# Layer-normed rotary causal grouped-query attention, then a layer-normed int8 linear layer

A Trainium2 kernel in raw Bass, and a series of changes to it. Each change is traced through the code, then its result is given.

The kernel normalises 16 token tiles, projects values, then runs 32 steps (4 batches by 8 key/value heads) of 16 units, one unit per query tile and head. Within a step TensorE issues scores, transposes and probability-value products, ScalarE takes exponentials and high parts out of PSUM, VectorE takes maxima, low parts and normalised outputs, and the next step's three projection tiles are rotated by VectorE and gpsimd together. Float32 operands are split into a high and a low part, so that several matmuls add up to a precise product. The score banks rotate over four, the transpose banks `t_bank` over two, and `x_bank` is shared by projections, output transposes and output products. Every cross-engine hand-over is a counted semaphore, and a quantised linear layer with its own normalisation ends the kernel.

## The inputs

The reference program's inputs, by name, type and shape:

~~~text
L0_attn_x: float32 [4, 512, 256]
L0_attn_Wq: float32 [256, 2048]
L0_attn_Wk: float32 [256, 512]
L0_attn_Wv: float32 [256, 512]
L0_attn_Wo: float32 [2048, 256]
L0_ffn_weight: int8 [256, 256]
L0_ffn_w_scale: float32 [256, 1]
L0_ffn_bias: float32 [256]
~~~

## The kernel

This version passes the check below.

~~~python
import numpy as np
import concourse.bass as bass
from concourse import mybir
from contextlib import ExitStack
BATCH, SEQ, EMB = 4, 512, 256
HEADS, KV_HEADS, HEAD_DIM = 32, 8, 64
GROUP_HEADS = HEADS // KV_HEADS
LN_EPS, QUANT_EPS, QUANT_MAX = 1e-5, 1e-7, 127.0
P = 128
TOK_TILES = BATCH * SEQ // P
Q_TILES = SEQ // P
K_TILES = EMB // P
STEPS = BATCH * KV_HEADS
UNITS = Q_TILES * GROUP_HEADS
PROJ_TILES = 3
KEYS = 2
GROUP_COLS = (GROUP_HEADS + 2) * HEAD_DIM
LAG = 3
ATTEND_LAG = 2
PROJECT_AT = {0: 0, 1: 1, 4: 2}
ROTATE_AT = {3: 0, 4: 1, 7: 2}
HIGH_AT = {6: 0, 7: 1, 10: 2}
MASKED = -3.0e38
PROB_SCALE = 2.0 ** 14
VALUE_SCALE = 2.0 ** 10
EXPONENT_BITS = 0x7F800000
LEAST_SUM = 1e-30
ROUND_MAGIC = 1.5 * 2.0 ** 23
HI, LO = 0, 1
WO_STAGES = 6
WO_CHUNKS = HEADS * HEAD_DIM // (2 * P)
LN_STEPS = 5
def attention_ffn_kernel(nc: bass.Bass, x: bass.AP, w_group: bass.AP, w_value: bass.AP, w_out: bass.AP,
                         ffn_weight: bass.AP, ffn_scale: bass.AP, ffn_bias: bass.AP,
                         cos_table: bass.AP, sin_table: bass.AP, out: bass.AP):
    f32, f32r, bf16, f16 = mybir.dt.float32, mybir.dt.float32r, mybir.dt.bfloat16, mybir.dt.float16
    ALU, ACT, AX = mybir.AluOpType, mybir.ActivationFunctionType, mybir.AxisListType
    x_tiles = x.rearrange("b (i p) e -> p (b i) e", p=P)
    out_tiles = out.rearrange("b (i p) e -> p (b i) e", p=P)
    ctx = ExitStack()
    with ctx:
        def sb(name, shape, dt):
            return ctx.enter_context(nc.sbuf_tensor(name, shape, dt))
        def pb(name):
            return ctx.enter_context(nc.psum_tensor(name, [P, 512], f32))
        def sem(name):
            return ctx.enter_context(nc.semaphore(name))
        ident = sb("ident", [P, P], f32)
        ident_b = sb("ident_b", [P, P], bf16)
        mask = sb("mask", [P, P], bf16)
        zero = sb("zero", [P, 1], f32)
        ones = sb("ones", [P, P], f32)
        pow_rows = sb("pow_rows", [P, KV_HEADS], f32)
        cos = sb("cos", [P, SEQ], f32)
        sin = sb("sin", [P, SEQ], f32)
        resid = sb("resid", [P, TOK_TILES, EMB], f32)
        xT = sb("xT", [P, 2, K_TILES, TOK_TILES * P], f32r)
        value = sb("value", [P, 2, TOK_TILES, KV_HEADS * HEAD_DIM], f16)
        wo = sb("wo", [P, 2, HEADS * HEAD_DIM // P, EMB], f32r)
        wv = sb("wv", [P, 2, K_TILES, KV_HEADS * HEAD_DIM], f32r)
        wg_raw = [sb(f"wg_raw{n}", [P, K_TILES, GROUP_COLS], f32) for n in range(2)]
        wg = [sb(f"wg{n}", [P, 2, K_TILES, GROUP_COLS], f32r) for n in range(2)]
        vg = [sb(f"vg{n}", [P, 2, Q_TILES, HEAD_DIM], f16) for n in range(2)]
        qT = [sb(f"qT{n}", [P, GROUP_HEADS, SEQ], f32r) for n in range(2)]
        kT = [sb(f"kT{n}", [P, 2, SEQ], f32r) for n in range(2)]
        raw = [sb(f"raw{n}", [P, SEQ], f32)[:, :] for n in range(PROJ_TILES)]
        swp = [sb(f"swp{n}", [P, SEQ], f32)[:, :] for n in range(PROJ_TILES)]
        q_hi, q_lo = [wv[:, HI, j, :] for j in range(KEYS)], [wv[:, LO, j, :] for j in range(KEYS)]
        prob = [sb(f"prob{n}", [P, SEQ], f32) for n in range(2)]
        probT = [sb(f"probT{n}", [P, 2, SEQ], f16) for n in range(4)]
        neg_max = sb("neg_max", [P, 4], f32)
        row_sum = sb("row_sum", [P, UNITS * 2], f32)
        row_inv = sb("row_inv", [P, GROUP_HEADS], f32)
        o_norm = sb("o_norm", [P, GROUP_HEADS * HEAD_DIM], f32)
        oT = sb("oT", [P, 2, 2 * P], f32r)
        stats = sb("stats", [P, TOK_TILES, 6], f32)
        mean_var = sb("mean_var", [P, TOK_TILES, 2], f32)
        ve = sb("ve", [P, TOK_TILES], f32)
        root_t = sb("root_t", [P, TOK_TILES], f32)
        tmp = sb("tmp", [P, TOK_TILES], f32)
        rstd = sb("rstd", [P, TOK_TILES], f32)
        xn = [sb(f"xn{n}", [P, EMB], f32) for n in range(2)]
        fw_raw = sb("fw_raw", [P, K_TILES, EMB // 4], mybir.dt.int32)
        fw_b = sb("fw_b", [P, K_TILES, EMB], bf16)
        fwT = sb("fwT", [P, K_TILES, EMB], bf16)
        fscale = sb("fscale", [P, EMB], f32)
        fbias = sb("fbias", [P, EMB], f32)
        in_scale = sb("in_scale", [P, TOK_TILES], f32)
        in_inv = sb("in_inv", [P, TOK_TILES], f32)
        qi = [sb(f"qi{n}", [P, EMB], bf16) for n in range(2)]
        qiT = [sb(f"qiT{n}", [P, K_TILES, P], bf16) for n in range(2)]
        ffn16 = sb("ffn16", [P, EMB], f16)
        wo_stage = [prob[0][:, :], prob[1][:, :]] + [probT[n][:, :, :].rearrange("p a n -> p (a n)").bitcast(f32)
                                                     for n in range(4)]
        wv_abs, wv_pow, wv_inv = swp, swp[0], swp[1]
        qa, qb, scaled = raw[0][:, 0:EMB], raw[1][:, 0:EMB], swp[0][:, 0:EMB]
        xn_all = value[:, 0, :, :].bitcast(f32)
        s_bank = [pb(f"s_bank{n}") for n in range(4)]
        t_bank = [pb(f"t_bank{n}") for n in range(2)]
        o_bank = pb("o_bank")
        x_bank = pb("x_bank")
        const_zeroed, const_ready = sem("const_zeroed"), sem("const_ready")
        x_loaded, wv_loaded = sem("x_loaded"), sem("wv_loaded")
        wo_loaded = [sem(f"wo_loaded{n}") for n in range(WO_STAGES)]
        tables_loaded, ffn_loaded = sem("tables_loaded"), sem("ffn_loaded")
        wg_loaded = [sem(f"wg_loaded{n}") for n in range(2)]
        vg_loaded = [sem(f"vg_loaded{n}") for n in range(2)]
        wv_hi, wv_lo, wo_hi, wo_lo = sem("wv_hi"), sem("wv_lo"), sem("wo_hi"), sem("wo_lo")
        wg_hi, wg_lo = sem("wg_hi"), sem("wg_lo")
        stats_done, aggr_done, ln_step, root_done = sem("stats_done"), sem("aggr_done"), sem("ln_step"), sem("root_done")
        xn_ready, xn_turned, xT_hi, xT_lo = sem("xn_ready"), sem("xn_turned"), sem("xT_hi"), sem("xT_lo")
        v_done, v_hi, v_lo = sem("v_done"), sem("v_hi"), sem("v_lo")
        wv_step, wv_summed, pow_spread, pow_kept = sem("wv_step"), sem("wv_summed"), sem("pow_spread"), sem("pow_kept")
        proj_done, raw_kept = sem("proj_done"), sem("raw_kept")
        swapped = [sem(f"swapped{n}") for n in range(PROJ_TILES)]
        rope_first, rope_second, rope_done, hi_kept, lo_kept = sem("rope_first"), sem("rope_second"), sem("rope_done"), sem("hi_kept"), sem("lo_kept")
        q_placed = [sem(f"q_placed{n}") for n in range(2)]
        scores_done, max_done, exp_done = sem("scores_done"), sem("max_done"), sem("exp_done")
        turned, probT_hi, probT_lo, pv_done = sem("turned"), sem("probT_hi"), sem("probT_lo"), sem("pv_done")
        inv_done, o_normed, o_turned = sem("inv_done"), sem("o_normed"), sem("o_turned")
        oT_hi, oT_lo, wo_done, resid_added = sem("oT_hi"), sem("oT_lo"), sem("wo_done"), sem("resid_added")
        fw_cast, fw_turned, fwT_kept = sem("fw_cast"), sem("fw_turned"), sem("fwT_kept")
        amax_done, quant_step, q_ready, q_turned = sem("amax_done"), sem("quant_step"), sem("q_ready"), sem("q_turned")
        qT_kept, ffn_done, ffn_step, out_ready, stored = sem("qT_kept"), sem("ffn_done"), sem("ffn_step"), sem("out_ready"), sem("stored")
        block = ctx.enter_context(nc.Block())
        LAST = STEPS // 2 - 1
        def all_steps(eng, body):
            body(0, 0, True, False)
            body(0, 1, False, False)
            with eng.Fori(1, LAST) as it:
                body(it, 0, False, False)
                body(it, 1, False, False)
            body(LAST, 0, False, False)
            body(LAST, 1, False, True)
        def following(it, par):
            return (it, 1) if par == 0 else (it + 1, 0)
        def tile_no(it, par, j):
            return it * (2 * PROJ_TILES) + (PROJ_TILES * par + j), j, it * 2 + par
        def unit_no(it, par, u):
            return it * (2 * UNITS) + (par * UNITS + u)
        def part_no(it, par, v):
            return it * (2 * Q_TILES) + (par * Q_TILES + v)
        def query_part(it, par, v):
            if v >= 0:
                return it, par, v
            return (it - 1, 1, v + Q_TILES) if par == 0 else (it, 0, v + Q_TILES)
        def query_tile(v):
            return Q_TILES - 1 - v
        @block.sync
        def _(sp):
            for k in range(K_TILES):
                sp.dma_start(raw[k][:, :], w_value[k * P:(k + 1) * P, :]).then_inc(wv_loaded, 16)
            for b in range(BATCH):
                sp.dma_start(resid[:, b * Q_TILES:(b + 1) * Q_TILES, :],
                             x_tiles[:, b * Q_TILES:(b + 1) * Q_TILES, :]).then_inc(x_loaded, 16)
            sp.dma_start(cos[:, :], cos_table).then_inc(tables_loaded, 16)
            sp.dma_start(sin[:, :], sin_table).then_inc(tables_loaded, 16)
            sp.dma_start(fw_raw[:, :, :], ffn_weight.rearrange("(t p) k -> p t k", p=P)).then_inc(ffn_loaded, 16)
            sp.dma_start(fscale[:, :], ffn_scale.rearrange("n o -> o n").partition_broadcast(P)).then_inc(ffn_loaded, 16)
            sp.dma_start(fbias[:, :], ffn_bias.rearrange("(o n) -> o n", o=1).partition_broadcast(P)).then_inc(ffn_loaded, 16)
            for c in range(WO_CHUNKS):
                if c >= WO_STAGES:
                    sp.wait_ge(wo_lo, c - WO_STAGES + 1)
                sp.dma_start(wo_stage[c % WO_STAGES].rearrange("p (t n) -> p t n", n=EMB),
                             w_out[c * 2 * P:(c + 1) * 2 * P, :].rearrange("(t p) n -> p t n", p=P))\
                    .then_inc(wo_loaded[c % WO_STAGES], 16)
            def swap_halves(it, par, j):
                T, ring, _ = tile_no(it, par, j)
                sp.wait_ge(raw_kept, T + 1)
                for q in range(4):
                    o = q ^ 1
                    sp.dma_start(swp[ring][32 * q:32 * q + 32, :], raw[ring][32 * o:32 * o + 32, :])\
                        .then_inc(swapped[ring], 16)
            def place_queries(it, par, j):
                T, _, _ = tile_no(it, par, j)
                sp.wait_ge(lo_kept, T + 1)
                for a in range(2):
                    h = 2 * j + a
                    rows = slice(64 * a, 64 * a + 64)
                    sp.dma_start(qT[par][0:64, h, :].bitcast(f32), q_hi[j][rows, :].bitcast(f32)).then_inc(q_placed[j], 16)
                    sp.dma_start(qT[par][64:128, h, :].bitcast(f32), q_lo[j][rows, :].bitcast(f32)).then_inc(q_placed[j], 16)
            def projected(it, par):
                for j in range(PROJ_TILES):
                    swap_halves(it, par, j)
                place_queries(it, par, 0)
                place_queries(it, par, 1)
            projected(0, 0)
            def step(it, par, first, last):
                if not last:
                    projected(*following(it, par))
            all_steps(sp, step)
            for t in range(TOK_TILES):
                sp.wait_ge(out_ready, t + 1)
                sp.dma_start(out_tiles[:, t, :], resid[:, t, :]).then_inc(stored, 16)
            sp.wait_ge(stored, 16 * TOK_TILES)
        @block.gpsimd
        def _(pool):
            def load_group_weights(it, par):
                if not (isinstance(it, int) and it == 0):
                    pool.wait_ge(wg_lo, it * 2 + (par - 1))
                g = (it * 2 + par) % KV_HEADS
                nc.gpsimd.dma_start(wg_raw[par][:, :, :],
                             w_group[bass.ds(g, 1), :, :].rearrange("o (k p) n -> p (o k) n", p=P))\
                    .then_inc(wg_loaded[par], 16)
            def load_values(it, par):
                s = it * 2 + par
                b, g = s // KV_HEADS, s % KV_HEADS
                if isinstance(s, int) and s == 0:
                    pool.wait_ge(v_lo, TOK_TILES)
                if not (isinstance(it, int) and it == 0):
                    pool.wait_ge(pv_done, unit_no(it, par, -UNITS))
                for a in (HI, LO):
                    nc.gpsimd.dma_start(vg[par][:, a, :, :], value[:, a, bass.ds(b * Q_TILES, Q_TILES),
                                                                   bass.ds(g * HEAD_DIM, HEAD_DIM)])\
                        .then_inc(vg_loaded[par], 16)
            for par in range(2):
                load_group_weights(0, par)
            nc.gpsimd.memset(ones[:, :], 1.0).then_inc(const_ready, 1)
            nc.gpsimd.memset(ident[:, :], 0.0).then_inc(const_zeroed, 1)
            nc.gpsimd.memset(ident_b[:, :], 0.0).then_inc(const_zeroed, 1)
            nc.gpsimd.memset(mask[:, :], 0.0).then_inc(const_zeroed, 1)
            nc.gpsimd.memset(zero[:, :], 0.0).then_inc(const_zeroed, 1)
            pool.wait_ge(const_zeroed, 4)
            for m in (ident, ident_b):
                nc.gpsimd.affine_select(out=m[:, :], in_=m[:, :], compare_op=ALU.not_equal, fill=1.0, base=0,
                                        pattern=[[-1, P]], channel_multiplier=1).then_inc(const_ready, 1)
            nc.gpsimd.affine_select(out=mask[:, :], in_=mask[:, :], compare_op=ALU.is_ge, fill=MASKED, base=0,
                                    pattern=[[-1, P]], channel_multiplier=1).then_inc(const_ready, 1)
            def split_group_weights(it, par):
                t = it * 2 + par
                pool.wait_ge(wg_loaded[par], it * 16 + 16)
                if not (isinstance(it, int) and it == 0):
                    pool.wait_ge(proj_done, it * 6 + (3 * par - 3))
                nc.gpsimd.tensor_tensor(wg[par][:, HI, :, :], wg_raw[par][:, :, :],
                                        zero[:, :].unsqueeze(2).broadcast_to([P, K_TILES, GROUP_COLS]),
                                        ALU.add).then_inc(wg_hi, 1)
                pool.wait_ge(wg_hi, t + 1)
                nc.gpsimd.tensor_tensor(wg[par][:, LO, :, :], wg_raw[par][:, :, :],
                                        wg[par][:, HI, :, :].bitcast(f32), ALU.subtract).then_inc(wg_lo, 1)
            for par in range(2):
                split_group_weights(0, par)
            def rotate_second(it, par, j):
                T, ring, use = tile_no(it, par, j)
                pool.wait_ge(swapped[ring], use * 64 + 64)
                nc.gpsimd.tensor_tensor(swp[ring][:, :], swp[ring][:, :], sin[:, :], ALU.mult).then_inc(rope_second, 1)
                pool.wait_ge(rope_second, T + 1)
                pool.wait_ge(rope_first, T + 1)
                nc.gpsimd.tensor_tensor(raw[ring][:, :], raw[ring][:, :], swp[ring][:, :], ALU.add).then_inc(rope_done, 1)
            def keep_low(it, par, j):
                T, ring, _ = tile_no(it, par, j)
                pool.wait_ge(hi_kept, T + 1)
                high, low = (kT[par][:, HI, :], kT[par][:, LO, :]) if j == KEYS else (q_hi[j], q_lo[j])
                nc.gpsimd.tensor_tensor(low, raw[ring][:, :], high.bitcast(f32), ALU.subtract).then_inc(lo_kept, 1)
            def rotate_and_split(it, par):
                rotate_second(it, par, 0)
                rotate_second(it, par, 1)
                keep_low(it, par, 0)
                rotate_second(it, par, KEYS)
                keep_low(it, par, 1)
                keep_low(it, par, KEYS)
            pool.wait_ge(tables_loaded, 32)
            rotate_and_split(0, 0)
            load_values(0, 0)
            def step(it, par, first, last):
                more = not (isinstance(it, int) and it == LAST)
                if more:
                    load_group_weights(it + 1, par)
                if not last:
                    load_values(*following(it, par))
                    rotate_and_split(*following(it, par))
                if more:
                    split_group_weights(it + 1, par)
            all_steps(pool, step)
        @block.tensor
        def _(pe):
            def turn_xn(t):
                pe.wait_ge(xn_ready, t + 1)
                if t >= 4:
                    pe.wait_ge(xT_lo, t - 3)
                for k in range(K_TILES):
                    last = nc.tensor.transpose(s_bank[t % 4][:, k * P:(k + 1) * P],
                                               xn[t % 2][:, k * P:(k + 1) * P], ident[:, :])
                last.then_inc(xn_turned, 1)
            def split_product(out_ap, left, right, n):
                for k in range(n):
                    for a, b in ((HI, HI), (HI, LO), (LO, HI)):
                        last = nc.tensor.matmul(out_ap, left(a, k), right(b, k),
                                                start=(k == 0 and (a, b) == (HI, HI)),
                                                stop=(k == n - 1 and (a, b) == (LO, HI)))
                return last
            def values(t):
                pe.wait_ge(xT_lo, t + 1)
                if t == 0:
                    pe.wait_ge(wv_lo, K_TILES)
                if t >= 2:
                    pe.wait_ge(v_lo, t - 1)
                split_product(t_bank[t % 2][:, :],
                              lambda a, k: xT[:, a, k, t * P:(t + 1) * P],
                              lambda b, k: wv[:, b, k, :], K_TILES).then_inc(v_done, 1)
            pe.wait_ge(const_ready, 4)
            pe.wait_ge(wv_step, K_TILES)
            for k in range(K_TILES):
                last = nc.tensor.matmul(o_bank[:, :], ones[:, :], wv_abs[k][:, :], start=(k == 0), stop=(k == K_TILES - 1))
            last.then_inc(wv_summed, 1)
            pe.wait_ge(wv_step, K_TILES + 2)
            for g in range(KV_HEADS):
                for a in range(2):
                    last = nc.tensor.matmul(x_bank[HEAD_DIM * a:HEAD_DIM * (a + 1), g:g + 1],
                                            wv_pow[:, g * HEAD_DIM:(g + 1) * HEAD_DIM], ident[:, 0:1],
                                            start=True, stop=True)
            last.then_inc(pow_spread, 1)
            turn_xn(0)
            for t in range(TOK_TILES):
                if t + 1 < TOK_TILES:
                    turn_xn(t + 1)
                values(t)
            pe.wait_ge(fw_cast, 1)
            for n in range(K_TILES):
                for k in range(K_TILES):
                    last = nc.tensor.transpose(o_bank[:, :].bitcast(bf16)[:, k * EMB + n * P:k * EMB + (n + 1) * P],
                                               fw_b[:, n, k * P:(k + 1) * P], ident_b[:, :])
            last.then_inc(fw_turned, 1)
            def project(it, par, j):
                b = (it * 2 + par) // KV_HEADS
                cols = slice(j * P, (j + 1) * P)
                if j == 0:
                    pe.wait_ge(wg_lo, it * 2 + (par + 1))
                split_product(x_bank[:, :],
                              lambda a, k: wg[par][:, a, k, cols],
                              lambda c, k: xT[:, c, k, bass.ds(b * SEQ, SEQ)], K_TILES).then_inc(proj_done, 1)
            def scores(it, par, u):
                i, h = query_tile(u // GROUP_HEADS), u % GROUP_HEADS
                U, n = unit_no(it, par, u), (i + 1) * P
                if not (isinstance(U, int) and U < 4):
                    pe.wait_ge(exp_done, U - 3)
                if u == 0:
                    pe.wait_ge(lo_kept, tile_no(it, par, KEYS)[0] + 1)
                if u in (0, 2):
                    pe.wait_ge(q_placed[h // 2], it * 128 + (64 * par + 64))
                bank, q = s_bank[(par * UNITS + u) % 4], qT[par][:, h, i * P:(i + 1) * P]
                nc.tensor.matmul(bank[:, 0:n], q, kT[par][:, HI, 0:n], start=True, stop=False)
                nc.tensor.matmul(bank[:, 0:n], q, kT[par][:, LO, 0:n], start=False, stop=False)
                nc.tensor.matmul(bank[:, i * P:n], ident_b[:, :], mask[:, :], start=False, stop=True)\
                    .then_inc(scores_done, 1)
            def turn(it, par, u):
                i, U, ring = query_tile(u // GROUP_HEADS), unit_no(it, par, u), u % 2
                pe.wait_ge(exp_done, U + 1)
                if not (isinstance(U, int) and U < 2):
                    pe.wait_ge(probT_lo, U - 1)
                for k in range(i + 1):
                    last = nc.tensor.transpose(t_bank[ring][:, k * P:(k + 1) * P],
                                               prob[ring][:, k * P:(k + 1) * P], ident[:, :])
                last.then_inc(turned, 1)
            def attend(it, par, u):
                h, U, ring, i = u % GROUP_HEADS, unit_no(it, par, u), u % 4, query_tile(u // GROUP_HEADS)
                pe.wait_ge(probT_lo, U + 1)
                if u == 0:
                    pe.wait_ge(vg_loaded[par], it * 32 + 32)
                if h == 0 and not (isinstance(U, int) and U == 0):
                    pe.wait_ge(o_normed, part_no(it, par, u // GROUP_HEADS))
                for k in range(i + 1):
                    for a, b in ((HI, HI), (HI, LO), (LO, HI)):
                        last = nc.tensor.matmul(o_bank[:, h * HEAD_DIM:(h + 1) * HEAD_DIM],
                                                probT[ring][:, a, k * P:(k + 1) * P], vg[par][:, b, k, :],
                                                start=(k == 0 and (a, b) == (HI, HI)),
                                                stop=(k == i and (a, b) == (LO, HI)))
                last.then_inc(pv_done, 1)
            def turn_output(it, par, v):
                J = part_no(it, par, v)
                pe.wait_ge(o_normed, J + 1)
                if not (isinstance(J, int) and J == 0):
                    pe.wait_ge(resid_added, J)
                for a in range(2):
                    last = nc.tensor.transpose(x_bank[:, a * P:(a + 1) * P], o_norm[:, a * P:(a + 1) * P], ident[:, :])
                last.then_inc(o_turned, 1)
            def out_product(it, par, v):
                g, J = (it * 2 + par) % KV_HEADS, part_no(it, par, v)
                pe.wait_ge(oT_lo, J + 1)
                split_product(x_bank[:, EMB:2 * EMB],
                              lambda a, k: oT[:, a, k * P:(k + 1) * P],
                              lambda c, k: wo[:, c, g * 2 + k, :], 2).then_inc(wo_done, 1)
            for j in range(PROJ_TILES):
                if j >= 1:
                    pe.wait_ge(raw_kept, j)
                project(0, 0, j)
            pe.wait_ge(xT_lo, TOK_TILES)
            for u in range(LAG):
                scores(0, 0, u)
            def step(it, par, first, last):
                nit, npar = following(it, par)
                T = it * 6 + (3 * par + 3)
                J = part_no(it, par, 0)
                for u in range(UNITS):
                    if u + LAG < UNITS:
                        scores(it, par, u + LAG)
                    elif not last:
                        scores(nit, npar, u + LAG - UNITS)
                    turn(it, par, u)
                    if u >= ATTEND_LAG:
                        attend(it, par, u - ATTEND_LAG)
                    elif not first:
                        attend(it - 1 if par == 0 else it, 1 - par, UNITS + u - ATTEND_LAG)
                    if u in PROJECT_AT and not last:
                        j = PROJECT_AT[u]
                        if j == 1 or first:
                            pe.wait_ge(raw_kept, T + j)
                        else:
                            pe.wait_ge(resid_added, J - 1 if j == 0 else J)
                        project(nit, npar, j)
                    if u % 4 == 2 and not (first and u == 2):
                        if u == 2 and not last:
                            pe.wait_ge(raw_kept, T + 2)
                        if u == 6 and not last:
                            pe.wait_ge(raw_kept, T + 3)
                        turn_output(*query_part(it, par, u // 4 - 1))
                    if u % 4 == 3 and not (first and u == 3):
                        if first and u == 7:
                            pe.wait_ge(wo_lo, WO_CHUNKS)
                        out_product(*query_part(it, par, u // 4 - 1))
            all_steps(pe, step)
            for u in range(UNITS - ATTEND_LAG, UNITS):
                attend(LAST, 1, u)
            turn_output(LAST, 1, Q_TILES - 1)
            out_product(LAST, 1, Q_TILES - 1)
            def turn_quant(t):
                pe.wait_ge(q_ready, t + 1)
                if t >= 2:
                    pe.wait_ge(qT_kept, t - 1)
                for k in range(K_TILES):
                    last = nc.tensor.transpose(t_bank[t % 2][:, :].bitcast(bf16)[:, k * P:(k + 1) * P],
                                               qi[t % 2][:, k * P:(k + 1) * P], ident_b[:, :])
                last.then_inc(q_turned, 1)
            def ffn_product(t):
                pe.wait_ge(qT_kept, t + 1)
                if t >= 4:
                    pe.wait_ge(ffn_step, 3 * (t - 4) + 1)
                for k in range(K_TILES):
                    last = nc.tensor.matmul(s_bank[t % 4][:, 0:EMB], qiT[t % 2][:, k, :], fwT[:, k, :],
                                            start=(k == 0), stop=(k == K_TILES - 1))
                last.then_inc(ffn_done, 1)
            pe.wait_ge(fwT_kept, 1)
            turn_quant(0)
            for t in range(TOK_TILES):
                if t + 1 < TOK_TILES:
                    turn_quant(t + 1)
                ffn_product(t)
        @block.scalar
        def _(act):
            for k in range(K_TILES):
                act.wait_ge(wv_step, K_TILES + 4 + k)
                nc.scalar.activation(wv[:, HI, k, :], raw[k][:, :], ACT.Copy).then_inc(wv_hi, 1)
            def keep_value(t):
                act.wait_ge(v_done, t + 1)
                nc.scalar.activation(value[:, HI, t, :], t_bank[t % 2][:, :], ACT.Copy).then_inc(v_hi, 1)
            def scale_wo(c):
                if c == 0:
                    act.wait_ge(pow_kept, 1)
                act.wait_ge(wo_loaded[c % WO_STAGES], 16 * (c // WO_STAGES) + 16)
                nc.scalar.activation(wo[:, HI, 2 * c:2 * c + 2, :].rearrange("p t n -> p (t n)"), wo_stage[c % WO_STAGES],
                                     ACT.Copy, scale=pow_rows[:, c:c + 1]).then_inc(wo_hi, 1)
            def root(n):
                act.wait_ge(ln_step, n)
                nc.scalar.activation(root_t[:, :], ve[:, :], ACT.Sqrt).then_inc(root_done, 1)
            root(1)
            for t in range(TOK_TILES):
                act.wait_ge(xn_turned, t + 1)
                nc.scalar.activation(xT[:, HI, :, t * P:(t + 1) * P],
                                     s_bank[t % 4][:, 0:EMB].rearrange("p (k n) -> p k n", k=K_TILES),
                                     ACT.Copy).then_inc(xT_hi, 1)
                if t >= 1:
                    keep_value(t - 1)
                if t % 2 == 1:
                    scale_wo(t // 2)
            keep_value(TOK_TILES - 1)
            act.wait_ge(fw_turned, 1)
            nc.scalar.activation(fwT[:, :, :].rearrange("p k n -> p (k n)"), o_bank[:, :].bitcast(bf16)[:, 0:2 * EMB],
                                 ACT.Copy).then_inc(fwT_kept, 1)
            def keep_raw(it, par, j):
                T, ring, _ = tile_no(it, par, j)
                act.wait_ge(proj_done, T + 1)
                if not (isinstance(T, int) and T < PROJ_TILES):
                    act.wait_ge(lo_kept, T - 2)
                nc.scalar.activation(raw[ring][:, :], x_bank[:, :], ACT.Copy,
                                     scale=(1.0 if j == KEYS else HEAD_DIM ** -0.5)).then_inc(raw_kept, 1)
            def keep_high(it, par, j):
                T, ring, _ = tile_no(it, par, j)
                act.wait_ge(rope_done, T + 1)
                if not (isinstance(it, int) and it == 0):
                    act.wait_ge(scores_done, unit_no(it, par, -UNITS))
                if j < KEYS and not (isinstance(T, int) and T < PROJ_TILES):
                    act.wait_ge(q_placed[j], it * 128 + 64 * par)
                dst = kT[par][:, HI, :] if j == KEYS else q_hi[j]
                nc.scalar.activation(dst, raw[ring][:, :], ACT.Copy).then_inc(hi_kept, 1)
            def exponentials(it, par, u):
                U, n = unit_no(it, par, u), (query_tile(u // GROUP_HEADS) + 1) * P
                slot = par * UNITS + u
                act.wait_ge(max_done, U + 1)
                if not (isinstance(U, int) and U < 2):
                    act.wait_ge(turned, U - 1)
                nc.scalar.activation(prob[u % 2][:, 0:n], s_bank[slot % 4][:, 0:n], ACT.Exp,
                                     bias=neg_max[:, slot % 4:slot % 4 + 1],
                                     accum_out=row_sum[:, slot:slot + 1]).then_inc(exp_done, 1)
            def keep_probT(it, par, u):
                U, n = unit_no(it, par, u), (query_tile(u // GROUP_HEADS) + 1) * P
                act.wait_ge(turned, U + 1)
                if not (isinstance(U, int) and U < 4):
                    act.wait_ge(pv_done, U - 3)
                nc.scalar.activation(probT[u % 4][:, HI, 0:n], t_bank[u % 2][:, 0:n], ACT.Copy,
                                     scale=PROB_SCALE).then_inc(probT_hi, 1)
            def keep_oT(it, par, v):
                J = part_no(it, par, v)
                act.wait_ge(o_turned, J + 1)
                if not (isinstance(J, int) and J == 0):
                    act.wait_ge(wo_done, J)
                nc.scalar.activation(oT[:, HI, :], x_bank[:, 0:EMB], ACT.Copy).then_inc(oT_hi, 1)
            for j in range(PROJ_TILES):
                keep_raw(0, 0, j)
                if j >= 1:
                    keep_high(0, 0, j - 1)
            keep_high(0, 0, 2)
            act.wait_ge(wo_lo, WO_CHUNKS)
            for u in range(LAG - 1):
                exponentials(0, 0, u)
            def step(it, par, first, last):
                nit, npar = following(it, par)
                for u in range(UNITS):
                    keep_probT(it, par, u)
                    if u + LAG - 1 < UNITS:
                        exponentials(it, par, u + LAG - 1)
                    elif not last:
                        exponentials(nit, npar, u + LAG - 1 - UNITS)
                    if u in PROJECT_AT and not last:
                        keep_raw(nit, npar, PROJECT_AT[u])
                    if u in HIGH_AT and not last:
                        keep_high(nit, npar, HIGH_AT[u])
                    if u % 4 == 2 and not (first and u == 2):
                        keep_oT(*query_part(it, par, u // 4 - 1))
            all_steps(act, step)
            keep_oT(LAST, 1, Q_TILES - 1)
            root(2 + LN_STEPS)
            for t in range(TOK_TILES):
                act.wait_ge(q_turned, t + 1)
                if t >= 2:
                    act.wait_ge(ffn_done, t - 1)
                nc.scalar.activation(qiT[t % 2][:, :, :].rearrange("p k n -> p (k n)"),
                                     t_bank[t % 2][:, :].bitcast(bf16)[:, 0:EMB], ACT.Copy).then_inc(qT_kept, 1)
        @block.vector
        def _(dve):
            def normaliser(n):
                nc.vector.tensor_scalar(ve[:, :], mean_var[:, :, 1], LN_EPS, None, ALU.add).then_inc(ln_step, 1)
                dve.wait_ge(root_done, n + 1)
                at = n * (LN_STEPS + 1) + 1
                for out_ap, fn in (
                    (tmp, lambda o: nc.vector.reciprocal(o, root_t[:, :])),
                    (tmp, lambda o: nc.vector.tensor_tensor(o, tmp[:, :], ve[:, :], ALU.mult)),
                    (tmp, lambda o: nc.vector.tensor_tensor(o, tmp[:, :], root_t[:, :], ALU.add)),
                    (tmp, lambda o: nc.vector.tensor_scalar(o, tmp[:, :], 0.5, None, ALU.mult)),
                    (rstd, lambda o: nc.vector.reciprocal(o, tmp[:, :])),
                ):
                    fn(out_ap[:, :]).then_inc(ln_step, 1)
                    at += 1
                    dve.wait_ge(ln_step, at)
            def statistics(n):
                for t in range(TOK_TILES):
                    if n == 0 and t % Q_TILES == 0:
                        dve.wait_ge(x_loaded, 16 * BATCH)
                    nc.vector.bn_stats(stats[:, t, :], resid[:, t, :]).then_inc(stats_done, 1)
                for t in range(TOK_TILES):
                    dve.wait_ge(stats_done, n * TOK_TILES + TOK_TILES)
                    nc.vector.bn_aggr(mean_var[:, t, :], stats[:, t, :]).then_inc(aggr_done, 1)
                dve.wait_ge(aggr_done, (n + 1) * TOK_TILES)
                normaliser(n)
            dve.wait_ge(wv_loaded, 32)
            for k in range(K_TILES):
                nc.vector.scalar_tensor_tensor(out=wv_abs[k][:, :], in0=raw[k][:, :], scalar=-1.0, in1=raw[k][:, :],
                                               op0=ALU.mult, op1=ALU.max).then_inc(wv_step, 1)
            dve.wait_ge(wv_summed, 1)
            nc.vector.tensor_scalar(wv_pow[:, :], o_bank[:, :], LEAST_SUM, None, ALU.max).then_inc(wv_step, 1)
            dve.wait_ge(wv_step, K_TILES + 1)
            bits = wv_pow[:, :].bitcast(mybir.dt.int32)
            nc.vector.tensor_scalar(bits, bits, EXPONENT_BITS, None, ALU.bitwise_and).then_inc(wv_step, 1)
            dve.wait_ge(wv_step, K_TILES + 2)
            nc.vector.reciprocal(wv_inv[:, :], wv_pow[:, :]).then_inc(wv_step, 1)
            dve.wait_ge(wv_step, K_TILES + 3)
            for k in range(K_TILES):
                nc.vector.scalar_tensor_tensor(out=raw[k][:, :], in0=raw[k][:, :], scalar=VALUE_SCALE, in1=wv_inv[:, :],
                                               op0=ALU.mult, op1=ALU.mult).then_inc(wv_step, 1)
            dve.wait_ge(pow_spread, 1)
            nc.vector.tensor_copy(pow_rows[:, :], x_bank[:, 0:KV_HEADS]).then_inc(pow_kept, 1)
            statistics(0)
            def value_low(t):
                dve.wait_ge(v_hi, t + 1)
                nc.vector.tensor_tensor(value[:, LO, t, :], t_bank[t % 2][:, :], value[:, HI, t, :],
                                        ALU.subtract).then_inc(v_lo, 1)
            def wo_low(c):
                dve.wait_ge(wo_hi, c + 1)
                nc.vector.scalar_tensor_tensor(out=wo[:, LO, 2 * c:2 * c + 2, :].rearrange("p t n -> p (t n)"),
                                               in0=wo_stage[c % WO_STAGES], scalar=pow_rows[:, c:c + 1],
                                               in1=wo[:, HI, 2 * c:2 * c + 2, :].rearrange("p t n -> p (t n)").bitcast(f32),
                                               op0=ALU.mult, op1=ALU.subtract).then_inc(wo_lo, 1)
            def normalise(t):
                if t >= 2:
                    dve.wait_ge(xn_turned, t - 1)
                nc.vector.tensor_scalar(xn[t % 2][:, :], resid[:, t, :], mean_var[:, t, 0:1], rstd[:, t:t + 1],
                                        ALU.subtract, ALU.mult).then_inc(xn_ready, 1)
            normalise(0)
            normalise(1)
            for k in range(K_TILES):
                dve.wait_ge(wv_hi, k + 1)
                nc.vector.tensor_tensor(wv[:, LO, k, :], raw[k][:, :], wv[:, HI, k, :].bitcast(f32),
                                        ALU.subtract).then_inc(wv_lo, 1)
            for t in range(TOK_TILES):
                dve.wait_ge(xT_hi, t + 1)
                cols = slice(t * P, (t + 1) * P)
                nc.vector.tensor_tensor(xT[:, LO, :, cols],
                                        s_bank[t % 4][:, 0:EMB].rearrange("p (k n) -> p k n", k=K_TILES),
                                        xT[:, HI, :, cols].bitcast(f32), ALU.subtract).then_inc(xT_lo, 1)
                if t + 2 < TOK_TILES:
                    normalise(t + 2)
                if t >= 1:
                    value_low(t - 1)
                if t % 2 == 1:
                    wo_low(t // 2)
            value_low(TOK_TILES - 1)
            dve.wait_ge(ffn_loaded, 48)
            nc.vector.tensor_copy(fw_b[:, :, :], fw_raw[:, :, :].bitcast(mybir.dt.int8)).then_inc(fw_cast, 1)
            dve.wait_ge(tables_loaded, 32)
            def rotate_first(it, par, j):
                T, ring, use = tile_no(it, par, j)
                dve.wait_ge(swapped[ring], use * 64 + 64)
                nc.vector.tensor_tensor(raw[ring][:, :], raw[ring][:, :], cos[:, :], ALU.mult).then_inc(rope_first, 1)
            def keep_probT_low(it, par, u):
                U, n = unit_no(it, par, u), (query_tile(u // GROUP_HEADS) + 1) * P
                dve.wait_ge(probT_hi, U + 1)
                nc.vector.scalar_tensor_tensor(out=probT[u % 4][:, LO, 0:n], in0=t_bank[u % 2][:, 0:n], scalar=PROB_SCALE,
                                               in1=probT[u % 4][:, HI, 0:n], op0=ALU.mult, op1=ALU.subtract)\
                    .then_inc(probT_lo, 1)
            def maxima(it, par, u):
                U, slot, n = unit_no(it, par, u), (par * UNITS + u) % 4, (query_tile(u // GROUP_HEADS) + 1) * P
                dve.wait_ge(scores_done, U + 1)
                nc.vector.tensor_reduce(neg_max[:, slot:slot + 1], s_bank[slot][:, 0:n], AX.X, ALU.max,
                                        negate=True).then_inc(max_done, 1)
            def normalise_output(it, par, v):
                J = part_no(it, par, v)
                at = par * UNITS + v * GROUP_HEADS
                dve.wait_ge(pv_done, J * GROUP_HEADS + GROUP_HEADS)
                if not (isinstance(J, int) and J == 0):
                    dve.wait_ge(o_normed, J)
                nc.vector.reciprocal(row_inv[:, :], row_sum[:, at:at + GROUP_HEADS]).then_inc(inv_done, 1)
                dve.wait_ge(inv_done, J + 1)
                if not (isinstance(J, int) and J == 0):
                    dve.wait_ge(o_turned, J)
                heads = lambda ap: ap.rearrange("p (h d) -> p h d", d=HEAD_DIM)
                nc.vector.scalar_tensor_tensor(out=heads(o_norm[:, :]), in0=heads(o_bank[:, 0:GROUP_HEADS * HEAD_DIM]),
                                               scalar=1.0 / (PROB_SCALE * VALUE_SCALE),
                                               in1=row_inv[:, :].unsqueeze(2).broadcast_to([P, GROUP_HEADS, HEAD_DIM]),
                                               op0=ALU.mult, op1=ALU.mult).then_inc(o_normed, 1)
            def keep_oT_low(it, par, v):
                J = part_no(it, par, v)
                dve.wait_ge(oT_hi, J + 1)
                nc.vector.tensor_tensor(oT[:, LO, :], x_bank[:, 0:EMB], oT[:, HI, :].bitcast(f32),
                                        ALU.subtract).then_inc(oT_lo, 1)
            def add_product(it, par, v):
                J = part_no(it, par, v)
                b = (it * 2 + par) // KV_HEADS
                dve.wait_ge(wo_done, J + 1)
                if not (isinstance(J, int) and J == 0):
                    dve.wait_ge(resid_added, J)
                tile = resid[:, bass.ds(b * Q_TILES + query_tile(v), 1), :].rearrange("p o n -> p (o n)")
                nc.vector.tensor_tensor(tile, x_bank[:, EMB:2 * EMB], tile, ALU.add).then_inc(resid_added, 1)
            for j in range(PROJ_TILES):
                rotate_first(0, 0, j)
            for u in range(LAG):
                maxima(0, 0, u)
            def step(it, par, first, last):
                nit, npar = following(it, par)
                for u in range(UNITS):
                    if u % 4 == 0 and not (first and u < 8):
                        add_product(*query_part(it, par, u // 4 - 2))
                    if u + LAG < UNITS:
                        maxima(it, par, u + LAG)
                    elif not last:
                        maxima(nit, npar, u + LAG - UNITS)
                    if u % 4 == 3 and not (first and u == 3):
                        keep_oT_low(*query_part(it, par, u // 4 - 1))
                    if u % 4 == 1 and not (first and u == 1):
                        normalise_output(*query_part(it, par, u // 4 - 1))
                    keep_probT_low(it, par, u)
                    if u in ROTATE_AT and not last:
                        rotate_first(nit, npar, ROTATE_AT[u])
            all_steps(dve, step)
            add_product(LAST, 1, Q_TILES - 2)
            normalise_output(LAST, 1, Q_TILES - 1)
            keep_oT_low(LAST, 1, Q_TILES - 1)
            add_product(LAST, 1, Q_TILES - 1)
            dve.wait_ge(resid_added, STEPS * Q_TILES)
            statistics(1)
            for t in range(TOK_TILES):
                nc.vector.tensor_scalar(xn_all[:, t, :], resid[:, t, :], mean_var[:, t, 0:1], rstd[:, t:t + 1],
                                        ALU.subtract, ALU.mult).then_inc(xn_ready, 1)
            for t in range(TOK_TILES):
                dve.wait_ge(xn_ready, TOK_TILES + t + 1)
                nc.vector.tensor_reduce(in_scale[:, t:t + 1], xn_all[:, t, :], AX.X, ALU.max,
                                        apply_absolute_value=True).then_inc(amax_done, 1)
            dve.wait_ge(amax_done, TOK_TILES)
            nc.vector.tensor_scalar(in_scale[:, :], in_scale[:, :], QUANT_EPS, 1.0 / QUANT_MAX,
                                    ALU.max, ALU.mult).then_inc(quant_step, 1)
            dve.wait_ge(quant_step, 1)
            nc.vector.reciprocal(in_inv[:, :], in_scale[:, :]).then_inc(quant_step, 1)
            dve.wait_ge(quant_step, 2)
            def quantise(t):
                at = 2 + 2 * t
                if t >= 1:
                    dve.wait_ge(q_ready, t)
                nc.vector.tensor_scalar(qa, xn_all[:, t, :], in_inv[:, t:t + 1], QUANT_MAX,
                                        ALU.mult, ALU.min).then_inc(quant_step, 1)
                dve.wait_ge(quant_step, at + 1)
                nc.vector.tensor_scalar(qb, qa, -QUANT_MAX - 1.0, ROUND_MAGIC,
                                        ALU.max, ALU.add).then_inc(quant_step, 1)
                dve.wait_ge(quant_step, at + 2)
                if t >= 2:
                    dve.wait_ge(q_turned, t - 1)
                nc.vector.tensor_scalar(qi[t % 2][:, :], qb, ROUND_MAGIC, None,
                                        ALU.subtract).then_inc(q_ready, 1)
            def finish(t):
                dve.wait_ge(ffn_done, t + 1)
                if t >= 1:
                    dve.wait_ge(ffn_step, 3 * t - 1)
                nc.vector.scalar_tensor_tensor(out=scaled, in0=s_bank[t % 4][:, 0:EMB],
                                               scalar=in_scale[:, t:t + 1], in1=fscale[:, :],
                                               op0=ALU.mult, op1=ALU.mult).then_inc(ffn_step, 1)
                dve.wait_ge(ffn_step, 3 * t + 1)
                if t >= 1:
                    dve.wait_ge(out_ready, t)
                nc.vector.tensor_tensor(ffn16[:, :], scaled, fbias[:, :], ALU.add).then_inc(ffn_step, 2)
                dve.wait_ge(ffn_step, 3 * t + 3)
                nc.vector.tensor_tensor(resid[:, t, :], resid[:, t, :], ffn16[:, :], ALU.add).then_inc(out_ready, 1)
            quantise(0)
            quantise(1)
            for t in range(TOK_TILES):
                if t + 2 < TOK_TILES:
                    quantise(t + 2)
                finish(t)
_OUTS = [((BATCH, SEQ, EMB), "float32")]
def rope_tables():
    half = HEAD_DIM // 2
    one = np.float32(1.0)
    freq = one / np.power(np.float32(10000.0), np.arange(half, dtype=np.float32) / np.float32(half))
    angle = np.arange(SEQ, dtype=np.float32)[:, None] * freq[None, :]
    c, s = np.cos(angle).T, np.sin(angle).T
    return np.ascontiguousarray(np.concatenate([c, c, c, c])), np.ascontiguousarray(np.concatenate([-s, s, -s, s]))
def kernel(**inputs):
    import concourse.bacc as bacc
    from concourse.bass_utils import run_bass_kernel_spmd
    a = {k: np.ascontiguousarray(v) for k, v in inputs.items()}
    wq = a["L0_attn_Wq"].reshape(EMB, KV_HEADS, GROUP_HEADS * HEAD_DIM)
    wk = a["L0_attn_Wk"].reshape(EMB, KV_HEADS, HEAD_DIM)
    w_group = np.ascontiguousarray(np.concatenate([wq, wk, wk], axis=2).transpose(1, 0, 2))
    cos_table, sin_table = rope_tables()
    ins = [("x", a["L0_attn_x"]), ("w_group", w_group), ("w_value", a["L0_attn_Wv"]), ("w_out", a["L0_attn_Wo"]),
           ("ffn_weight", a["L0_ffn_weight"].view(np.int32)), ("ffn_scale", a["L0_ffn_w_scale"]), ("ffn_bias", a["L0_ffn_bias"]),
           ("cos_table", cos_table), ("sin_table", sin_table)]
    nc = bacc.Bacc("TRN2", target_bir_lowering=False, num_devices=1)
    arrays, args = {}, []
    for name, v in ins:
        arrays[f"in_{name}"] = v
        args.append(nc.dram_tensor(f"in_{name}", v.shape, mybir.dt.from_np(v.dtype), kind="ExternalInput").ap())
    for i, (shape, dtype) in enumerate(_OUTS):
        args.append(nc.dram_tensor(f"out_{i}", shape, mybir.dt.from_np(np.dtype(dtype)), kind="ExternalOutput").ap())
    attention_ffn_kernel(nc, *args)
    r = run_bass_kernel_spmd(nc, [arrays], core_ids=[0])
    return r.results[0]["out_0"]
~~~

## The check

Each version is built for the chip and then run in the instruction-level simulator with its race detector on. The run must end, and the outputs must be finite and agree with the reference within bounds. A version can fail by a data race (a PSUM bank conflict among them), a semaphore race, a deadlock, NaN or inf, wrong values, a read of memory that it has not written, or a refusal by the build. The simulator fills memory that was never written with NaN and refuses most reads of bytes that still belong to an earlier tile.

## Change 1, to the kernel above

This one passes the check and is taken as given; a later change starts from it.

~~~diff
--- before.py
+++ after.py
@@ -635,6 +635,11 @@
                 nc.vector.scalar_tensor_tensor(out=probT[u % 4][:, LO, 0:n], in0=t_bank[u % 2][:, 0:n], scalar=PROB_SCALE,
                                                in1=probT[u % 4][:, HI, 0:n], op0=ALU.mult, op1=ALU.subtract)\
                     .then_inc(probT_lo, 1)
+            def keep_low(it, par, j):
+                T, ring, _ = tile_no(it, par, j)
+                dve.wait_ge(hi_kept, T + 1)
+                high, low = (kT[par][:, HI, :], kT[par][:, LO, :]) if j == KEYS else (q_hi, q_lo)
+                nc.vector.tensor_tensor(low, raw[ring][:, :], high.bitcast(f32), ALU.subtract).then_inc(lo_kept, 1)
             def maxima(it, par, u):
                 U, slot, n = unit_no(it, par, u), (par * UNITS + u) % 4, (query_tile(u // GROUP_HEADS) + 1) * P
                 dve.wait_ge(scores_done, U + 1)
~~~

## Change 2, to the kernel above

~~~diff
--- before.py
+++ after.py
@@ -146,6 +146,10 @@
             return (it - 1, 1, v + Q_TILES) if par == 0 else (it, 0, v + Q_TILES)
         def query_tile(v):
             return Q_TILES - 1 - v
+        def unit_bank(u):
+            return t_bank[(u + (u + 1) // 4) % 2]
+        def output_bank(v):
+            return t_bank[v % 2]
         @block.sync
         def _(sp):
             for k in range(K_TILES):
@@ -346,9 +350,12 @@
                 i, U, ring = query_tile(u // GROUP_HEADS), unit_no(it, par, u), u % 2
                 pe.wait_ge(exp_done, U + 1)
                 if not (isinstance(U, int) and U < 2):
-                    pe.wait_ge(probT_lo, U - 1)
+                    if u % 4:
+                        pe.wait_ge(probT_lo, U if u % 4 == 3 else U - 1)
+                    elif not (isinstance(U, int) and U == 4):
+                        pe.wait_ge(oT_lo, part_no(it, par, u // 4) - 1)
                 for k in range(i + 1):
-                    last = nc.tensor.transpose(t_bank[ring][:, k * P:(k + 1) * P],
+                    last = nc.tensor.transpose(unit_bank(u)[:, k * P:(k + 1) * P],
                                                prob[ring][:, k * P:(k + 1) * P], ident[:, :])
                 last.then_inc(turned, 1)
             def attend(it, par, u):
~~~

The change adds `unit_bank` and `output_bank`, makes `turn` write its transposes into `unit_bank(u)`, and replaces its `probT_lo` wait with `probT_lo` or `oT_lo` waits chosen by `u % 4`. Two things are to be checked: whether `keep_probT` and `keep_probT_low` read the bank `turn` wrote for that unit, and whether the new waits cover every earlier reader of that bank.

`keep_probT` and `keep_probT_low` both still read `t_bank[u % 2][:, 0:n]`. For units 0 to 4, `unit_bank(u)` selects banks 0, 1, 0, 0, 1, while `u % 2` selects 0, 1, 0, 1, 0. At unit 3 the two part: its transposes go into `t_bank[0]`, while both readers take unit 1's old contents of `t_bank[1]`.

In the first step `turn` of unit 4 writes `t_bank[1]`. There `u % 4` is 0 and `U == 4`, so neither new wait is taken and only `pe.wait_ge(exp_done, U + 1)`, a count of 5, remains. ScalarE posts the fifth `exp_done` in its unit 2 pass, one pass before it issues `keep_probT` of unit 3. That read waits for `turned` at 4, which `turn` of unit 3 posts. On TensorE, `attend` of unit 1 awaits `probT_lo` 2 and `scores` of unit 7 awaits `exp_done` 4, so nothing there waits for the read either.

TensorE's write and ScalarE's read of `t_bank[1]` are therefore unordered, a collision that the Trainium skill's PSUM page says the hardware does not arbitrate. It arises mid-run; the stale operands would show only in the final comparison.

Verdict: it fails with a data race.

Result: the version failed with a data race.

~~~text
PsumBankConflict: PSUM bank conflict (core 0): Activation READ(t_bank1) and the earlier PE WRITE(t_bank1) both use PSUM bank 5, partitions 0-31, and nothing orders them: the earlier instruction is PE instruction #247 and engine Activation is only synchronized with PE instructions through #229. Two engines may not access one 2048-byte PSUM bank within the same 32-partition quadrant at the same time, reads included and whether or not their bytes overlap (here partitions 0-127 on PE and 0-127 on Activation): the bank is one single-ported RAM per partition and the hardware does not arbitrate. On trn2 the NEFF runs to completion and NRT reports TRAINIUM_NC_ERROR_TYPE_PSUM_COLLISION (NRT_EXEC_COMPLETED_WITH_ERR, code 1004), a colliding read can return corrupted data and a colliding Activation or DVE write is mostly dropped; measured for every pairing of a PE write, an Activation read or write and a DVE read or write in one block, clean across quadrants and across banks. Order the two with a semaphore wait, or put them on different banks. (neuron-cc's scheduler fences such pairs, in a pass concourse does not run; Tile serializes the accesses to each PSUM bank.)
[cut]
~~~

## Change 3, on top of change 1

~~~diff
--- before.py
+++ after.py
@@ -19,7 +19,8 @@
 ATTEND_LAG = 2
 PROJECT_AT = {0: 0, 1: 1, 4: 2}
 ROTATE_AT = {3: 0, 4: 1, 7: 2}
-HIGH_AT = {6: 0, 7: 1, 10: 2}
+HIGH_AT = {5: 0, 7: 1, 10: 2}
+LOW_AT = {6: 0, 8: 1, 11: 2}
 MASKED = -3.0e38
 PROB_SCALE = 2.0 ** 14
 VALUE_SCALE = 2.0 ** 10
@@ -65,7 +66,7 @@
         kT = [sb(f"kT{n}", [P, 2, SEQ], f32r) for n in range(2)]
         raw = [sb(f"raw{n}", [P, SEQ], f32)[:, :] for n in range(PROJ_TILES)]
         swp = [sb(f"swp{n}", [P, SEQ], f32)[:, :] for n in range(PROJ_TILES)]
-        q_hi, q_lo = [wv[:, HI, j, :] for j in range(KEYS)], [wv[:, LO, j, :] for j in range(KEYS)]
+        q_hi, q_lo = wv[:, HI, 0, :], wv[:, HI, 1, :]
         prob = [sb(f"prob{n}", [P, SEQ], f32) for n in range(2)]
         probT = [sb(f"probT{n}", [P, 2, SEQ], f16) for n in range(4)]
         neg_max = sb("neg_max", [P, 4], f32)
@@ -177,12 +178,13 @@
                 for a in range(2):
                     h = 2 * j + a
                     rows = slice(64 * a, 64 * a + 64)
-                    sp.dma_start(qT[par][0:64, h, :].bitcast(f32), q_hi[j][rows, :].bitcast(f32)).then_inc(q_placed[j], 16)
-                    sp.dma_start(qT[par][64:128, h, :].bitcast(f32), q_lo[j][rows, :].bitcast(f32)).then_inc(q_placed[j], 16)
+                    sp.dma_start(qT[par][0:64, h, :].bitcast(f32), q_hi[rows, :].bitcast(f32)).then_inc(q_placed[j], 16)
+                    sp.dma_start(qT[par][64:128, h, :].bitcast(f32), q_lo[rows, :].bitcast(f32)).then_inc(q_placed[j], 16)
             def projected(it, par):
-                for j in range(PROJ_TILES):
-                    swap_halves(it, par, j)
+                swap_halves(it, par, 0)
+                swap_halves(it, par, 1)
                 place_queries(it, par, 0)
+                swap_halves(it, par, KEYS)
                 place_queries(it, par, 1)
             projected(0, 0)
             def step(it, par, first, last):
@@ -246,20 +248,9 @@
                 pool.wait_ge(rope_second, T + 1)
                 pool.wait_ge(rope_first, T + 1)
                 nc.gpsimd.tensor_tensor(raw[ring][:, :], raw[ring][:, :], swp[ring][:, :], ALU.add).then_inc(rope_done, 1)
-            def keep_low(it, par, j):
-                T, ring, _ = tile_no(it, par, j)
-                pool.wait_ge(hi_kept, T + 1)
-                high, low = (kT[par][:, HI, :], kT[par][:, LO, :]) if j == KEYS else (q_hi[j], q_lo[j])
-                nc.gpsimd.tensor_tensor(low, raw[ring][:, :], high.bitcast(f32), ALU.subtract).then_inc(lo_kept, 1)
-            def rotate_and_split(it, par):
-                rotate_second(it, par, 0)
-                rotate_second(it, par, 1)
-                keep_low(it, par, 0)
-                rotate_second(it, par, KEYS)
-                keep_low(it, par, 1)
-                keep_low(it, par, KEYS)
             pool.wait_ge(tables_loaded, 32)
-            rotate_and_split(0, 0)
+            for j in range(PROJ_TILES):
+                rotate_second(0, 0, j)
             load_values(0, 0)
             def step(it, par, first, last):
                 more = not (isinstance(it, int) and it == LAST)
@@ -267,7 +258,8 @@
                     load_group_weights(it + 1, par)
                 if not last:
                     load_values(*following(it, par))
-                    rotate_and_split(*following(it, par))
+                    for j in range(PROJ_TILES):
+                        rotate_second(*following(it, par), j)
                 if more:
                     split_group_weights(it + 1, par)
             all_steps(pool, step)
@@ -366,10 +358,7 @@
                                                 stop=(k == i and (a, b) == (LO, HI)))
                 last.then_inc(pv_done, 1)
             def turn_output(it, par, v):
-                J = part_no(it, par, v)
-                pe.wait_ge(o_normed, J + 1)
-                if not (isinstance(J, int) and J == 0):
-                    pe.wait_ge(resid_added, J)
+                pe.wait_ge(o_normed, part_no(it, par, v) + 1)
                 for a in range(2):
                     last = nc.tensor.transpose(x_bank[:, a * P:(a + 1) * P], o_norm[:, a * P:(a + 1) * P], ident[:, :])
                 last.then_inc(o_turned, 1)
@@ -487,9 +476,11 @@
                 act.wait_ge(rope_done, T + 1)
                 if not (isinstance(it, int) and it == 0):
                     act.wait_ge(scores_done, unit_no(it, par, -UNITS))
-                if j < KEYS and not (isinstance(T, int) and T < PROJ_TILES):
-                    act.wait_ge(q_placed[j], it * 128 + 64 * par)
-                dst = kT[par][:, HI, :] if j == KEYS else q_hi[j]
+                if j == 1:
+                    act.wait_ge(q_placed[0], it * 128 + (64 * par + 64))
+                elif j == 0 and not (isinstance(T, int) and T == 0):
+                    act.wait_ge(q_placed[1], it * 128 + 64 * par)
+                dst = kT[par][:, HI, :] if j == KEYS else q_hi
                 nc.scalar.activation(dst, raw[ring][:, :], ACT.Copy).then_inc(hi_kept, 1)
             def exponentials(it, par, u):
                 U, n = unit_no(it, par, u), (query_tile(u // GROUP_HEADS) + 1) * P
@@ -675,6 +666,9 @@
                 nc.vector.tensor_tensor(tile, x_bank[:, EMB:2 * EMB], tile, ALU.add).then_inc(resid_added, 1)
             for j in range(PROJ_TILES):
                 rotate_first(0, 0, j)
+                if j >= 1:
+                    keep_low(0, 0, j - 1)
+            keep_low(0, 0, KEYS)
             for u in range(LAG):
                 maxima(0, 0, u)
             def step(it, par, first, last):
@@ -688,9 +682,11 @@
                         maxima(nit, npar, u + LAG - UNITS)
                     if u % 4 == 3 and not (first and u == 3):
                         keep_oT_low(*query_part(it, par, u // 4 - 1))
+                    keep_probT_low(it, par, u)
                     if u % 4 == 1 and not (first and u == 1):
                         normalise_output(*query_part(it, par, u // 4 - 1))
-                    keep_probT_low(it, par, u)
+                    if u in LOW_AT and not last:
+                        keep_low(nit, npar, LOW_AT[u])
                     if u in ROTATE_AT and not last:
                         rotate_first(nit, npar, ROTATE_AT[u])
             all_steps(dve, step)
~~~

The change moves `keep_low` from gpsimd to the vector engine, shares one `q_hi`/`q_lo` pair between both query tiles, reorders several calls, and removes `turn_output`'s `resid_added` wait. Two things are to be checked: whether `q_hi` and `q_lo` are rewritten only after `place_queries` has copied them, and whether `add_product` has finished reading `x_bank` before `turn_output` writes it.

`place_queries` issues four 16-count DMAs per query tile, so `q_placed[j]` gains 64 a step. For tile 1 `keep_high` awaits `it * 128 + (64 * par + 64)` on `q_placed[0]`, which includes tile 0 of the same step; for tile 0 it awaits `q_placed[1]` through the step before. `keep_low` writes `q_lo` only after `hi_kept` reaches `T + 1`, behind that wait. The DMAs in turn await `lo_kept`, so the shared pair is rewritten only after it is copied. The wait at scalar unit 7 is reachable: tile 0's low part is vector unit 6, its high part scalar unit 5. The prologue runs `keep_low` 0 before `rotate_first` 2, matching the sync order of `place_queries` 0 before the third swap.

`add_product` reads `x_bank[:, EMB:2 * EMB]`; `turn_output` of part J writes columns 0 to 255 of that bank after `o_normed` reaches J + 1. VectorE runs `add_product` of part J - 1 at `u % 4 == 0` and `normalise_output` of part J at `u % 4 == 1`. Its queue is strict FIFO by the Trainium skill's PSUM page, so that read precedes the `o_normed` increment.

Verdict: it passes the check.

Result: the version passed the check.

## Change 4, on top of change 3

~~~diff
--- before.py
+++ after.py
@@ -358,7 +358,10 @@
                                                 stop=(k == i and (a, b) == (LO, HI)))
                 last.then_inc(pv_done, 1)
             def turn_output(it, par, v):
-                pe.wait_ge(o_normed, part_no(it, par, v) + 1)
+                J = part_no(it, par, v)
+                pe.wait_ge(o_normed, J + 1)
+                if not (isinstance(J, int) and J == 0):
+                    pe.wait_ge(resid_added, J)
                 for a in range(2):
                     last = nc.tensor.transpose(x_bank[:, a * P:(a + 1) * P], o_norm[:, a * P:(a + 1) * P], ident[:, :])
                 last.then_inc(o_turned, 1)
~~~

The change makes `turn_output` wait, for every part but the first, until `resid_added` reaches `J`, besides its existing wait on `o_normed`. Two things are to be checked: whether `resid_added` can reach `J` without work that itself depends on this `turn_output`, and whether the count `J` corresponds to the `add_product` that last read `x_bank` before these transposes.

`resid_added` rises by one per `add_product`. The call for part J - 1 awaits `wo_done` at J, posted by `out_product` of part J - 1, which TensorE issues at `u % 4 == 3` of the block before. `turn_output` of part J comes at the next `u % 4 == 2`. On VectorE the same `add_product` stands at `u % 4 == 0`, ahead of `normalise_output` of part J at `u % 4 == 1`, whose `o_normed` was already awaited. For J = 2 in the first step: `out_product` of part 1 at unit 11, `add_product` at vector unit 12, `normalise_output` at 13, `turn_output` at 14. None of these needs the waiting transposes. After the loops, J = 127 awaits `add_product(LAST, 1, Q_TILES - 2)`, which precedes the last `normalise_output`.

The `add_product` calls run in part order, each awaiting the one before through `dve.wait_ge(resid_added, J)`. A count of J therefore means parts 0 to J - 1 have been read out of `x_bank`. Part J's own call needs `wo_done` J + 1, from an `out_product` behind this `turn_output`, so J names exactly the last earlier `add_product` and can be reached.

Verdict: it passes the check.

Result: the version passed the check.
